# A change to a kernel

A Trainium2 kernel in raw Bass for eight cores. Each change is traced through the code before it is run; then its result is given, and at the end why.

## The inputs

From the reference program:

~~~python
kernel_name = 'mk_seq_postln_d1_jaxref_1024_2b0b7f'
~~~

The reference program's inputs, by name, type and shape, before any split over the cores:

~~~text
L0_attn_x: float32 [4, 4096, 1024]
L0_attn_W_in: float32 [1024, 3072]
L0_attn_b_in: float32 [3072]
L0_attn_k0: float32 [1, 1024, 128]
L0_attn_k1: float32 [1, 1024, 128]
L0_attn_gamma: float32 [1024]
L0_attn_beta: float32 [1024]
L0_attn_W_out: float32 [1024, 1024]
L0_attn_b_out: float32 [1024]
L0_ffn_norm1_w: float32 [1024]
L0_ffn_w1: float32 [4096, 1024]
L0_ffn_act_scale: float32 [1]
L0_ffn_act_bias: float32 [1]
L0_ffn_norm2_w: float32 [4096]
L0_ffn_w2: float32 [1024, 4096]
~~~

## The kernel

This version passes the check below. Parts that the changes do not touch are left out, as marked.

~~~python
import numpy as np
import ml_dtypes
import concourse.bass as bass
import concourse.mybir as mybir
# ... lines 5 to 12 stand in the diff
BFnp = ml_dtypes.bfloat16
D = 1024
OPROJ = 3072
HID = 4096
KS = 128
TILE = 128
NHALO = 2
NT = 16
NALL = NHALO + NT
NW1T = HID // TILE
NW2T = D // TILE
NWELEM = float(HID * D)
# ... lines 25 to 28 left out
def _phase_pair(phase_int, sgn):
    P = np.mod(phase_int, 256).astype(np.int64)
    S = np.asarray(sgn, np.float64).copy()
    quarter = (P % 64 == 0)
    v0 = np.select([P == 0, P == 64, P == 128, P == 192], [0.0, 1.0, 0.0, -1.0])
    S = np.where(quarter, S * v0, S)
    P = np.where(quarter, 64, P)
    return P.astype(np.float32), S.astype(np.float32)
def _host_consts():
# ... lines 38 to 41 left out
    def put(name, phase, sgn):
        P, S = _phase_pair(phase, np.broadcast_to(np.asarray(sgn, np.float64),
                                                  P0.shape))
        c["P_" + name] = P
        c["SGN_" + name] = S
# ... lines 47 to 92 left out
_DMA_LANES = {"DS": 12, "DQ": 6}
_SEMS = (("T", "V", "S", "Q")
         + tuple(f"DS{i}" for i in range(_DMA_LANES["DS"]))
         + tuple(f"DQ{i}" for i in range(_DMA_LANES["DQ"])))
_OWNER = {"T": "tensor", "V": "vector", "S": "scalar", "Q": "gpsimd"}
class Sch:
    def __init__(self):
        self.ops = {e: [] for e in _ENGS}
        self.cnt = {s: 0 for s in _SEMS}
        self.dma_rr = {"DS": 0, "DQ": 0}
    @staticmethod
    def _flat(deps):
        out = []
        def rec(d):
            if not d:
                return
            if isinstance(d, tuple) and len(d) == 2 and isinstance(d[0], str):
                out.append(d)
                return
            for x in d:
# ... lines 113 to 120 stand in the diff
                inc = {"tensor": "T", "vector": "V", "scalar": "S",
                       "gpsimd": "Q", "sync": None}[eng]
        tok = None
        if inc:
            if inc in _DMA_LANES:
                lane = self.dma_rr[inc]
                self.dma_rr[inc] = (lane + 1) % _DMA_LANES[inc]
                sem = f"{inc}{lane}"
                if self.cnt[sem] > 0:
                    deps = deps + ((sem, self.cnt[sem]),)
                self.cnt[sem] += 16
                tok = (sem, self.cnt[sem])
                self.ops[eng].append((fn, deps, sem))
                return tok
            self.cnt[inc] += 1
            tok = (inc, self.cnt[inc])
        self.ops[eng].append((fn, deps, inc))
        return tok
    def barrier(self):
        return tuple((s, v) for s, v in self.cnt.items() if v > 0)
    def replay(self, eng_name, e, sems):
# ... lines 142 to 148 stand in the diff
                    waited[s] = v
            inst = fn(e)
            if inc:
                assert inst is not None
                if inc.startswith("D"):
                    inst.then_inc(sems[inc], 16)
                else:
                    e.maybe_drain_then_inc((sems[inc], 1), fusable=True)
class Arena:
    def __init__(self, nc):
        self.nc = nc
        self.base = (nc.sbuf_base + 31) // 32 * 32
# ... lines 161 to 163 left out
    def alloc(self, name, shape, dtype):
# ... lines 165 to 167 left out
        assert self.cur <= self.total, \
# ... lines 169 to 171 left out
    def push(self):
        self.marks.append(self.cur)
    def pop(self):
        self.cur = self.marks.pop()
def build_nc():
# ... lines 177 to 181 left out
    x_own = din("x_own", [NT * TILE, D])
    x_halo = din("x_halo", [NHALO * TILE, D])
    hm = din("hm", [128, NHALO])
# ... lines 185 to 193 left out
    w1 = din("w1", [HID, D])
    as_i = din("as_i", [1, 1])
    ab_i = din("ab_i", [1, 1])
    nw2_r = din("nw2_r", [1, HID])
    w2 = din("w2", [D, HID])
    for cn, cs, _sd, cdd in _CONST_SPECS:
        din("c_" + cn, cs, cdd)
    out_d = nc.dram_tensor("out", [NT * TILE, D], F32, kind="ExternalOutput").ap()
    taps_d = {}
    for tname, _bk, tshape, tdt in _TAPS:
        taps_d[tname] = nc.dram_tensor(tname, tshape, tdt, kind="ExternalOutput").ap()
    sc_xp = nc.dram_tensor("sc_xp", [NT * TILE, D], BF16, kind="Internal").ap()
    sc_wq1 = nc.dram_tensor("sc_wq1", [HID, D], BF16, kind="Internal").ap()
    sc_wq2 = nc.dram_tensor("sc_wq2", [D, HID], BF16, kind="Internal").ap()
    ar = Arena(nc)
    A = ar.alloc
# ... lines 210 to 214 left out
    for tn in _TRIG_NAMES:
        cst[tn] = A("s_" + tn, [128, 128], _TRIG_SBUF_DT.get(tn, BF16))
    hm_s = A("hm_s", [128, NHALO], F32)
    epsc = A("epsc", [128, 2], F32)
    asab = A("asab", [128, 2], F32)
    mc1b = A("mc1b", [128, 1], F32)
    mc2b = A("mc2b", [128, 1], F32)
# ... lines 222 to 225 left out
    stat = {n: A("st_" + n, [128, 20], F32) for n in
            ("mu1", "m21", "rs1", "nmr1", "mu2", "m22", "rs2", "nmr2",
             "ssq", "amx1", "m1", "k1", "ss2", "amx2", "m2", "k2",
             "mu3", "m23", "rs3", "nmr3", "tmpa", "tmpb", "tmpc")}
    xp_t = [A(f"xp{i}", [128, D], BF16) for i in range(3)]
    out_t = A("outb", [128, D], F32)
# ... lines 232 to 254 left out
    ar.push()
    wqf = [A(f"wqf{i}", [128, HID], F32) for i in range(2)]
    wqb = [A(f"wqb{i}", [128, HID], BF16) for i in range(2)]
    wgt = A("wgt", [128, HID], BF16)
    totb = A("totb", [128, 1], F32)
    thrw = A("thrw", [128, 1], F32)
    nthrw = A("nthrw", [128, 1], F32)
    w_peak = ar.cur
    ar.pop()
    ar.push()
    wq1T = [A(f"wq1T{i}", [128, HID], BF16) for i in range(8)]
    wq2Tc = [A(f"wq2T{i}", [128, D], BF16) for i in range(32)]
# ... lines 267 to 282 stand in the diff
    psum_specs = [("ps_tr", [128, 1024], BF16), ("pj", [128, 1024], F32),
                  ("yc1", [128, 1024], F32), ("yc2", [128, 1024], F32),
                  ("ps_g", [128, 512], F32)]
    from contextlib import ExitStack
    ctx = ExitStack()
    ps = {n: ctx.enter_context(nc.psum_tensor(n, s, d)) for n, s, d in psum_specs}
    sems = {s: ctx.enter_context(nc.semaphore("sem_" + s)) for s in _SEMS}
    for _sn, _st in stat.items():
        sch.op("vector", (lambda st_: lambda e: e.memset(st_[:], 0.0))(_st), (), "V")
    tok_eps = sch.op("vector", lambda e: e.memset(epsc[:, 0:1], 1e-5), (), "V")
    tok_eps = sch.op("vector", lambda e: e.memset(epsc[:, 1:2], 1e-8), (tok_eps,), "V")
    free = {}
    tap_tok = {}
    def F(key):
        a, b = free.get(key), tap_tok.get(key)
        if b is None:
            return a
        return (a, b) if a is not None else b
    def pshalf(name, h):
        return ps[name][:, h * 512:(h + 1) * 512]
    def Fb(name):
        return (F(name + "0"), F(name + "1"))
    def setfree(name, tok):
        free[name + "0"] = tok
        free[name + "1"] = tok
    tok_cst = {}
    for cn, _s, csd, cdd in _CONST_SPECS:
        if cn.startswith("P_") or cn.startswith("SGN_"):
            continue
        if csd != cdd:
            tok_cst[cn] = sch.op("gpsimd", (lambda cn: lambda e: e.dma_start(
                out=cst[cn][:], in_=dram["c_" + cn]))(cn), (), "DQ")
        else:
            tok_cst[cn] = sch.op("sync", (lambda cn: lambda e: e.dma_start(
                out=cst[cn][:], in_=dram["c_" + cn]))(cn), (), "DS")
    _tp = 2.0 * np.pi
    _chi = float(np.float32(_tp / 256.0))
    _clo = float(np.float32(_tp / 256.0 - np.float64(_chi)))
    _thi = float(np.float32(_tp))
# ... lines 322 to 327 stand in the diff
        if _sin_set is None and ACT.Sin in fs:
            _sin_set = _i
# ... lines 330 to 336 stand in the diff
            ins=[], outs=[])))(_sin_set), (), None)
    stage = wf32[0]
    def _tslices(b):
        o = b * 640
        return (stage[:, o:o + 128], stage[:, o + 128:o + 256],
                stage[:, o + 256:o + 384], stage[:, o + 384:o + 512],
                stage[:, o + 512:o + 640])
    prev_gen = None
    prev_bank = [None, None]
    for ti, tn in enumerate(_TRIG_NAMES):
        b = ti % 2
        sP, sG, sA, sB, sC = _tslices(b)
        tokP = sch.op("sync", (lambda tn, sP: lambda e: e.dma_start(
            out=sP, in_=dram["c_P_" + tn]))(tn, sP), (prev_bank[b],), "DS")
        tokS = sch.op("sync", (lambda tn, sG: lambda e: e.dma_start(
            out=sG, in_=dram["c_SGN_" + tn]))(tn, sG), (prev_bank[b],), "DS")
        tg1 = sch.op("vector", (lambda sA, sP: lambda e: e.tensor_scalar(
            sA, sP, _chi, None, OP.mult))(sA, sP), (tokP,), "V")
        tg2 = sch.op("vector", (lambda sB, sP, sA: lambda e: e.scalar_tensor_tensor(
            sB, sP, _clo, sA, OP.mult, OP.add))(sB, sP, sA), (tg1,), "V")
        tg3 = sch.op("vector", (lambda sA, sP: lambda e: e.tensor_scalar(
            sA, sP, 128.5, None, OP.is_gt))(sA, sP), (tg2,), "V")
        tg4 = sch.op("vector", (lambda sC, sA, sB: lambda e: e.scalar_tensor_tensor(
            sC, sA, -_thi, sB, OP.mult, OP.add))(sC, sA, sB), (tg3,), "V")
        tg5 = sch.op("vector", (lambda sB, sA, sC: lambda e: e.scalar_tensor_tensor(
            sB, sA, -_tlo, sC, OP.mult, OP.add))(sB, sA, sC), (tg4,), "V")
        tg6 = sch.op("scalar", (lambda sC, sB: lambda e: e.activation(
            sC, sB, ACT.Sin))(sC, sB), (tg5,), "S")
        prev_gen = sch.op("vector", (lambda tn, sC, sG: lambda e: e.tensor_tensor(
            cst[tn][:], sC, sG, OP.mult))(tn, sC, sG), (tg6, tokS), "V")
        prev_bank[b] = prev_gen
        tok_cst[tn] = prev_gen
    sch.op("scalar", (lambda sid: lambda e: e.add_instruction(
        mybir.InstLoadActFuncSet(
            name=nc.get_next_instruction_name(), act_func_set_id=sid,
            ins=[], outs=[])))(_main_set), (prev_gen,), None)
    tok_hm = sch.op("sync", lambda e: e.dma_start(out=hm_s[:], in_=hm), (), "DS")
    tok_bin = sch.op("sync", lambda e: e.dma_start(
        out=thr_row[0:1, 0:1], in_=as_i), (), "DS")
    tok_abin = sch.op("sync", lambda e: e.dma_start(
        out=thr_row[0:1, 1:2], in_=ab_i), (), "DS")
    tok_ab_mm = sch.op("tensor", lambda e: e.matmul(
        ps["ps_g"][:, 0:2], cst["ones_row_f32"][:], thr_row[0:1, 0:2],
        start=True, stop=True), (tok_bin, tok_abin, tok_cst["ones_row_f32"]), "T")
    tok_asab = sch.op("vector", lambda e: e.tensor_copy(asab[:], ps["ps_g"][:, 0:2]),
                      (tok_ab_mm,), "V")
    free["ps_g"] = tok_asab
# ... lines 384 to 388 left out
    for ki, kd in ((0, k0_t), (1, k1_t)):
        tok_kload = sch.op("sync", (lambda kd: lambda e: e.dma_start(
            out=wf32[0][:, 0:8 * KS].rearrange("p (c k) -> p c k", c=8),
            in_=kd.rearrange("(c p) k -> p c k", p=128)))(kd),
            (F("wf32_0"),) if ki else (prev_gen,), "DS")
        tk_tr = None
        for c in range(8):
            tk_tr = sch.op("tensor", (lambda c: lambda e: e.transpose(
                ps["yc1"][:, c * 128:(c + 1) * 128], wf32[0][:, c * KS:(c + 1) * KS],
                cst["ident_f32"][:]))(c),
                (tok_kload, tok_cst["ident_f32"],
                 Fb("yc1") if c == 0 else None), "T")
        tok_kT = sch.op("vector", lambda e: e.tensor_copy(
            kT_b[:], ps["yc1"][:]), (tk_tr,), "V")
        setfree("yc1", tok_kT)
        free["wf32_0"] = tok_kT
        for tab, mat in (("C", "mc"), ("I", "mi"), ("B", "mb")):
            key = f"K{ki}{tab}"
            tmm = None
            for dc in range(2):
                tmm = sch.op("tensor", (lambda mat, dc: lambda e: e.matmul(
                    pshalf("pj", dc), cst[mat][:], kT_b[:, dc * 512:(dc + 1) * 512],
                    start=True, stop=True))(mat, dc),
                    (tok_kT, tok_cst[mat], F(f"pj{dc}")), "T" if dc == 1 else None)
            tev = sch.op("vector", (lambda key: lambda e: e.tensor_copy(
                Ktab[key][:], ps["pj"][:]))(key), (tmm,), "V")
            setfree("pj", tev)
        tok_k[ki] = tev
    bias_banks = [("pj", 0), ("pj", 1), ("yc1", 0), ("yc1", 1),
                  ("yc2", 0), ("yc2", 1)]
    gamma_s = stat["tmpa"]
    beta_s = stat["tmpb"]
    tok_gl = sch.op("sync", lambda e: e.dma_start(out=gamma_s[:, 0:8], in_=gamma_t), (), "DS")
    tok_bl = sch.op("sync", lambda e: e.dma_start(out=beta_s[:, 0:8], in_=beta_t), (), "DS")
# ... lines 423 to 425 left out
    for c in range(8):
        buf = c % 2
        tok_wdma = sch.op("sync", (lambda c, buf: lambda e: e.dma_start(
            out=wf32[buf][:], in_=W_in[c * 128:(c + 1) * 128, :]))(c, buf),
            prev_wdma[buf] + ((tok_k[1],) if c < 2 else ()), "DS")
# ... lines 431 to 433 left out
        for oc in range(6):
# ... lines 435 to 443 left out
    for oc in range(6):
# ... lines 445 to 459 left out
    def emit_ln_stats(j, srcbuf, pre, eps, deps):
        mu, m2m, rs_, nmr = (stat["mu" + pre], stat["m2" + pre],
# ... lines 462 to 464 left out
        tm2 = sch.op("scalar", (lambda: lambda e: e.activation(
            sq_sink[:, 0:srcbuf.shape[-1]] if False else sq_sink[:],
            srcbuf[:], ACT.Square, accum_out=m2m[:, j:j + 1]))(), deps, "S")
        tmua = sch.op("scalar", (lambda: lambda e: e.activation(
            mu[:, j:j + 1], mu[:, j:j + 1], ACT.Identity, scale=1.0 / D))(), (tmu,), "S")
        tm2a = sch.op("scalar", (lambda: lambda e: e.activation(
            m2m[:, j:j + 1], m2m[:, j:j + 1], ACT.Identity, scale=1.0 / D,
            bias=epsc[:, 0:1]))(), (tm2, tok_eps), "S")
        tmu2 = sch.op("scalar", (lambda: lambda e: e.activation(
            stat["tmpc"][:, j:j + 1], mu[:, j:j + 1], ACT.Square))(), (tmua,), "S")
        tvar = sch.op("vector", (lambda: lambda e: e.tensor_tensor(
            m2m[:, j:j + 1], m2m[:, j:j + 1], stat["tmpc"][:, j:j + 1], OP.subtract))(),
            (tm2a, tmu2), "V")
        trr = sch.op("scalar", (lambda: lambda e: e.activation(
            rs_[:, j:j + 1], m2m[:, j:j + 1], ACT.Ln))(), (tvar,), "S")
        trs = sch.op("scalar", (lambda: lambda e: e.activation(
            rs_[:, j:j + 1], rs_[:, j:j + 1], ACT.Exp, scale=-0.5))(), (trr,), "S")
        tnmr = sch.op("vector", (lambda: lambda e: e.scalar_tensor_tensor(
# ... lines 483 to 491 left out
    tok_xp_dma = [None] * NALL
    def tap(name, key_buf, deps, freekey=None):
        if not _TAPS:
            return
        for tname, bk, _s, _d in _TAPS:
            if bk == name:
                tk = sch.op("sync", (lambda tname, key_buf: lambda e: e.dma_start(
# ... lines 499 to 503 left out
    def emit_xload(j):
        xslot = j % 4
        src = x_halo[j * TILE:(j + 1) * TILE, :] if j < NHALO else \
# ... lines 507 to 509 left out
    def emit_ln1(j):
        xslot = j % 4
        trs, tnmr = emit_ln_stats(j, xr[xslot], "1", 1e-5, (tok_x[j],))
        xnb = j % 2
        tok_xn[j] = sch.op("scalar", (lambda j, xslot, xnb: lambda e: e.activation(
            xn[xnb][:], xr[xslot][:], ACT.Identity,
            bias=stat["nmr1"][:, j:j + 1], scale=stat["rs1"][:, j:j + 1]))(j, xslot, xnb),
# ... lines 517 to 519 left out
    def emit_front(j):
# ... lines 521 to 537 left out
        tmm = None
        for p in range(3):
            bankT = _PROJ_BANKS[p]
            for h in range(2):
                oc = 2 * p + h
                for c in range(8):
                    tmm = sch.op("tensor", (lambda oc, c, h, xnb, bankT: lambda e:
# ... lines 545 to 550 left out
                tmm = sch.op("tensor", (lambda oc, h, bankT: lambda e: e.matmul(
# ... lines 552 to 556 left out
            if j < NHALO and p == 0:
                tev = sch.op("vector", (lambda j, p, pslot, bankT: lambda e:
# ... lines 559 to 562 left out
            else:
                tev = sch.op("vector", (lambda p, pslot, bankT: lambda e:
# ... lines 565 to 571 left out
    def conv_hop(jj, src_bufs, src_toks, gate_buf, gate_off, gate_tok,
                 Kpre, dst_buf, dst_free_key, extra=()):
        tf1 = tf2 = None
        for dc in range(2):
# ... lines 576 to 585 left out
        for dc in range(2):
            tf2 = sch.op("tensor", (lambda dc: lambda e: e.matmul(
# ... lines 588 to 590 left out
            tf2 = sch.op("tensor", (lambda dc: lambda e: e.matmul(
# ... lines 592 to 596 left out
        for pi, (bank, tabk) in enumerate(
                (("yc1", Kpre + "C"), ("yc1", Kpre + "I"),
                 ("yc2", Kpre + "I"), ("yc2", Kpre + "B"))):
# ... lines 600 to 607 left out
        for dc in range(2):
# ... lines 609 to 631 left out
    def emit_conv2_wout(j):
# ... lines 633 to 651 left out
        tmm2 = None
        for oc in range(2):
            for c in range(8):
                tmm2 = sch.op("tensor", (lambda oc, c: lambda e: e.matmul(
# ... lines 656 to 661 left out
            tmm2 = sch.op("tensor", (lambda oc: lambda e: e.matmul(
# ... lines 663 to 676 left out
        xpb = j % 2
        tok_xp = sch.op("scalar", (lambda j, xpb: lambda e: e.activation(
            xp_t[xpb][:], r_buf[:], ACT.Identity,
            bias=stat["nmr2"][:, j:j + 1], scale=stat["rs2"][:, j:j + 1]))(j, xpb),
            (trs2, tnmr2, F(f"xp{xpb}")), "S")
        free["r_buf"] = tok_xp
        tok_xp_dma[j] = sch.op("gpsimd", (lambda j, xpb: lambda e: e.dma_start(
            out=sc_xp[(j - NHALO) * TILE:(j - NHALO + 1) * TILE, :],
            in_=xp_t[xpb][:]))(j, xpb), (tok_xp,), "DQ")
# ... lines 686 to 701 left out
    def wquant(wdram, ntiles, width, wsum, scdram, mc_t, wtcol):
        toks_sum = []
        prev = [F("wqf0"), F("wqf1")]
        for i in range(ntiles):
            buf = i % 2
            td = sch.op("gpsimd", (lambda i, buf: lambda e: e.dma_start(
                out=wqf[buf][:, 0:width], in_=wdram[i * 128:(i + 1) * 128, :]))(i, buf),
                barrierA + ((prev[buf],) if prev[buf] else ()), "DQ")
            ts_ = sch.op("vector", (lambda i, buf: lambda e: e.reduce_sum(
                wsum[:, i:i + 1], wqf[buf][:, 0:width], axis=AX,
                apply_absolute_value=True))(i, buf), (td,), "V")
            prev[buf] = ts_
            toks_sum.append(ts_)
        trow = sch.op("vector", (lambda: lambda e: e.reduce_sum(
            wtot[:, wtcol:wtcol + 1], wsum[:, 0:ntiles], axis=AX))(),
            tuple(toks_sum), "V")
        tap(f"wsum_{wtcol}", wsum, (trow,))
        tap(f"wtot_{wtcol}", wtot, (trow,), freekey="wtot")
        tmm = sch.op("tensor", (lambda: lambda e: e.matmul(
            ps["ps_g"][:, 0:1], cst["ones_sq_f32"][:], wtot[:, wtcol:wtcol + 1],
            start=True, stop=True))(), (trow, F("ps_g"), tok_cst["ones_sq_f32"]), "T")
        tev = sch.op("vector", (lambda: lambda e: e.tensor_copy(
            totb[:], ps["ps_g"][:, 0:1]))(), (tmm, F("totb")), "V")
        free["ps_g"] = tev
        tap(f"totb_{wtcol}", totb, (tev,), freekey="totb")
        tmc = sch.op("vector", (lambda: lambda e: e.tensor_scalar(
            mc_t[:], totb[:], 1.0 / NWELEM, 1e-5, OP.mult, OP.max))(), (tev,), "V")
        free["totb"] = tmc
        tth = sch.op("vector", (lambda: lambda e: e.tensor_scalar(
            thrw[:], mc_t[:], 0.5, None, OP.mult))(), (tmc, F("thrw")), "V")
        tnt = sch.op("vector", (lambda: lambda e: e.tensor_scalar(
            nthrw[:], thrw[:], -1.0, None, OP.mult))(), (tth, F("nthrw")), "V")
# ... lines 734 to 736 left out
        for i in range(ntiles):
            buf = i % 2
            td = sch.op("gpsimd", (lambda i, buf: lambda e: e.dma_start(
                out=wqf[buf][:, 0:width], in_=wdram[i * 128:(i + 1) * 128, :]))(i, buf),
                ((prev_d[buf],) if prev_d[buf] else (toks_sum[-1],)), "DQ")
            tg_ = sch.op("vector", (lambda i, buf: lambda e: e.tensor_scalar(
                wgt[:, 0:width], wqf[buf][:, 0:width], nthrw[:], None,
                OP.is_lt))(i, buf), (td, tnt, F("wgt")), "V")
            tq_ = sch.op("vector", (lambda i, buf: lambda e: e.scalar_tensor_tensor(
                wqb[buf][:, 0:width], wqf[buf][:, 0:width], thrw[:],
                wgt[:, 0:width], OP.is_gt, OP.subtract))(i, buf),
                (tg_, F(f"wqb{buf}")), "V")
            free["wgt"] = tq_
            prev_d[buf] = tq_
            tst = sch.op("sync", (lambda i, buf: lambda e: e.dma_start(
                out=scdram[i * 128:(i + 1) * 128, :], in_=wqb[buf][:, 0:width]))(i, buf),
                (tq_,), "DS")
            free[f"wqb{buf}"] = tst
            tlast = tst
            tstores.append(tst)
# ... lines 757 to 760 left out
        return tuple(tstores)
    tok_wq1 = wquant(w1, NW1T, D, wsum1, sc_wq1, mc1b, 0)
    tok_wq2 = wquant(w2, NW2T, HID, wsum2, sc_wq2, mc2b, 1)
    tap("mc1b", mc1b, tok_wq1)
    tap("mc2b", mc2b, tok_wq2)
    barrierW = sch.barrier()
    tok_wq1T = [None] * 8
    for dc in range(8):
        tok_wq1T[dc] = sch.op("sync", (lambda dc: lambda e: e.dma_start(
            out=wq1T[dc][:], in_=sc_wq1[:, dc * 128:(dc + 1) * 128],
            transpose=True))(dc), barrierW + tok_wq1, "DS")
    for dc in range(8):
        tap(f"wq1T{dc}", wq1T[dc], (tok_wq1T[dc],))
    tok_wq2T = [None] * 32
    for hc in range(32):
        tok_wq2T[hc] = sch.op("sync", (lambda hc: lambda e: e.dma_start(
            out=wq2Tc[hc][:], in_=sc_wq2[:, hc * 128:(hc + 1) * 128],
            transpose=True))(hc), barrierW + tok_wq2, "DS")
    tok_nw1row = sch.op("sync", lambda e: e.dma_start(
        out=t1[0:1, 0:D], in_=nw1_r), barrierW, "DS")
    tok_nw2row = sch.op("sync", lambda e: e.dma_start(
        out=t2f[0:1, 0:HID], in_=nw2_r), barrierW, "DS")
    tok_nwb = {}
    for oc in range(2):
        tm = sch.op("tensor", (lambda oc: lambda e: e.matmul(
            ps["ps_g"][:], cst["ones_row_f32"][:], t1[0:1, oc * 512:(oc + 1) * 512],
            start=True, stop=True))(oc), barrierW + (tok_nw1row, F("ps_g")), "T")
        tok_nwb[oc] = sch.op("vector", (lambda oc: lambda e: e.tensor_copy(
            nw1r[:, oc * 512:(oc + 1) * 512], ps["ps_g"][:]))(oc), (tm,), "V")
        free["ps_g"] = tok_nwb[oc]
    tok_nw1r = tok_nwb[1]
    tok_nw1r_T = tm
    for oc in range(8):
        tm = sch.op("tensor", (lambda oc: lambda e: e.matmul(
            ps["ps_g"][:], cst["ones_row_f32"][:], t2f[0:1, oc * 512:(oc + 1) * 512],
            start=True, stop=True))(oc), (tok_nw2row, F("ps_g")), "T")
        tok_nwb[oc] = sch.op("vector", (lambda oc: lambda e: e.tensor_copy(
            nw2r[:, oc * 512:(oc + 1) * 512], ps["ps_g"][:]))(oc), (tm,), "V")
        free["ps_g"] = tok_nwb[oc]
    tok_nw2r = tok_nwb[7]
# ... lines 801 to 1067 stand in the diff
        def _(e):
            sch.replay("sync", e, sems)
            for s, v in final:
                e.wait_ge(sems[s], v)
        @block.tensor
        def _(e):
            sch.replay("tensor", e, sems)
        @block.vector
        def _(e):
            sch.replay("vector", e, sems)
        @block.scalar
        def _(e):
# ... lines 1080 to 1086 left out
def kernel(L0_attn_x, L0_attn_W_in, L0_attn_b_in, L0_attn_k0, L0_attn_k1,
# ... lines 1088 to 1091 left out
    B, T, _ = x.shape
    consts = _host_consts()
    nc = build_nc()
    shared = {
# ... lines 1096 to 1109 left out
        "nw2_r": np.ascontiguousarray(np.asarray(L0_ffn_norm2_w, np.float32)).reshape(1, HID),
# ... lines 1111 to 1115 left out
    zeros_halo = np.zeros((NHALO * TILE, D), np.float32)
    hm0 = np.zeros((128, NHALO), np.float32)
    hm1 = np.ones((128, NHALO), np.float32)
    in_maps = []
    for core in range(8):
        b, h = core // 2, core % 2
        s = h * (NT * TILE)
        m = dict(shared)
        m["x_own"] = np.ascontiguousarray(x[b, s:s + NT * TILE])
# ... lines 1125 to 1127 left out
        else:
            m["x_halo"] = np.ascontiguousarray(x[b, s - NHALO * TILE:s])
            m["hm"] = hm1
        in_maps.append(m)
    res = run_bass_kernel_spmd(nc, in_maps, core_ids=list(range(8)))
    out = np.empty((B, T, D), res.results[0]["out"].dtype)
    for core in range(8):
        b, h = core // 2, core % 2
        s = h * (NT * TILE)
        out[b, s:s + NT * TILE] = res.results[core]["out"]
    return out
~~~

## The check

Each version is built for the chip and then run in the instruction-level simulator with its race detector on. The run must end, and the outputs must be finite and agree with the reference within bounds. A version can fail by a data race, a semaphore race, a deadlock, NaN or inf, wrong values, a read of memory that it has not written, or a refusal by the build. The simulator fills memory that was never written with NaN and refuses most reads of bytes that still belong to an earlier tile.

## Change 1, to the kernel above

~~~diff
--- before.py
+++ after.py
@@ -5,8 +5,7 @@
 from concourse.bass_utils import run_bass_kernel_spmd
 F32 = mybir.dt.float32
 BF16 = mybir.dt.bfloat16
-I32 = mybir.dt.int32
-U8 = mybir.dt.uint8
+F16 = mybir.dt.float16
 OP = mybir.AluOpType
 ACT = mybir.ActivationFunctionType
 AX = mybir.AxisListType.X
@@ -113,8 +112,8 @@
                 rec(x)
         rec(tuple(deps))
         return tuple(out)
-    def op(self, eng, fn, deps=(), inc=None):
-        deps = self._flat(deps)
+    def op(self, eng, fn, deps=(), inc=None, own=()):
+        deps = self._flat(deps) + tuple(("=" + s, v) for s, v in self._flat(own))
         if _LOCKSTEP:
             deps = self.barrier()
             if inc is None:
@@ -142,7 +141,9 @@
         waited = {}
         for fn, deps, inc in self.ops[eng_name]:
             for s, v in deps:
-                if _OWNER.get(s) == eng_name:
+                if s[0] == "=":
+                    s = s[1:]
+                elif _OWNER.get(s) == eng_name:
                     continue
                 if waited.get(s, 0) < v:
                     e.wait_ge(sems[s], v)
@@ -267,16 +268,17 @@
     nw1r = A("nw1r", [128, D], BF16)
     nw2r = A("nw2r", [128, HID], BF16)
     t1 = A("t1", [128, D], F32)
+    sqj = A("sqj", [128, 1024], BF16)
     xq1 = A("xq1", [128, D], BF16)
-    xq1T = A("xq1T", [128, D], BF16)
-    r1s = A("r1s", [128, 1024], F32)
+    xq1T = [A(f"xq1T{i}", [128, D], BF16) for i in range(2)]
+    r1s = [A(f"r1s{i}", [128, 1024], F32) for i in range(2)]
     t2f = A("t2f", [128, HID], F32)
-    it2s = [A(f"it2s{i}", [128, 1024], I32) for i in range(2)]
-    f2s = [A("f2s0", [128, 1024], BF16)]
-    g2s = [A("g2s0", [128, 1024], BF16)]
-    d2s = [A("d2s0", [128, 1024], BF16)]
-    xq2o = [A(f"xq2o{i}", [128, 1024], BF16) for i in range(3)]
-    xq2Tc = [A(f"xq2Tc{i}", [128, 1024], BF16) for i in range(2)]
+    q16 = [A(f"q16{i}", [128, 1024], F16) for i in range(2)]
+    xq2o = [A(f"xq2o{i}", [128, 1024], BF16) for i in range(2)]
+    xq2Tc = [A(f"xq2Tc{i}", [128, 1024], BF16) for i in range(3)]
+    bnst = A("bnst", [128, 12], F32)
+    mv3 = A("mv3", [128, 2 * NT], F32)
+    ch = A("ch", [128, 8 * 2 * NT], F32)
     b_peak = ar.cur
     ar.pop()
     sch = Sch()
@@ -322,6 +324,7 @@
     _tlo = float(np.float32(_tp - np.float64(_thi)))
     _sin_set = None
     _main_set = None
+    _sqrt_set = None
     from concourse.hw_specs import get_activation_tables
     for _i, _funcs in enumerate(get_activation_tables(nc.m.arch).values()):
         fs = set(_funcs)
@@ -330,7 +333,11 @@
         if _main_set is None and {ACT.Identity, ACT.Square, ACT.Relu,
                                   ACT.Ln, ACT.Exp}.issubset(fs):
             _main_set = _i
+        if _sqrt_set is None and {ACT.Identity, ACT.Square, ACT.Relu,
+                                  ACT.Sqrt}.issubset(fs):
+            _sqrt_set = _i
     assert _sin_set is not None and _main_set is not None
+    assert _sqrt_set is not None
     sch.op("scalar", (lambda sid: lambda e: e.add_instruction(
         mybir.InstLoadActFuncSet(
             name=nc.get_next_instruction_name(), act_func_set_id=sid,
@@ -801,267 +808,196 @@
     free["t1"] = tok_nw1r_T
     for _k in range(4):
         free[f"t2f{_k}"] = tm
-    def quant_round(dst_bf, src, m_col, itbuf, fbuf, gbuf, dbuf, width, deps,
-                    levels=1):
-        tcast = sch.op("scalar", (lambda: lambda e: e.activation(
-            itbuf[:, 0:width], src[:, 0:width], ACT.Identity, scale=m_col))(),
-            deps, "S")
-        tf = sch.op("vector", (lambda: lambda e: e.scalar_tensor_tensor(
-            fbuf[:, 0:width], src[:, 0:width], m_col, itbuf[:, 0:width],
-            OP.mult, OP.subtract))(), (tcast,), "V")
-        tabs = sch.op("scalar", (lambda: lambda e: e.activation(
-            dbuf[:, 0:width], fbuf[:, 0:width], ACT.Abs))(), (tf,), "S")
-        tsgn = sch.op("scalar", (lambda: lambda e: e.activation(
-            fbuf[:, 0:width], fbuf[:, 0:width], ACT.Sign))(), (tabs,), "S")
-        tn = sch.op("vector", (lambda: lambda e: e.tensor_scalar(
-            gbuf[:, 0:width], dbuf[:, 0:width], 0.5, None, OP.is_gt))(), (tabs,), "V")
-        for lv in range(1, levels):
-            tn = sch.op("vector", (lambda lv: lambda e: e.scalar_tensor_tensor(
-                gbuf[:, 0:width], dbuf[:, 0:width], 0.5 + lv, gbuf[:, 0:width],
-                OP.is_gt, OP.add))(lv), (tn,), "V")
-        td_ = sch.op("vector", (lambda: lambda e: e.tensor_tensor(
-            dbuf[:, 0:width], fbuf[:, 0:width], gbuf[:, 0:width], OP.mult))(),
-            (tn, tsgn), "V")
-        tq_ = sch.op("vector", (lambda: lambda e: e.tensor_tensor(
-            dst_bf[:, 0:width], itbuf[:, 0:width], dbuf[:, 0:width], OP.add))(),
-            (td_,), "V")
-        return tq_, tf
-    def rms_quant_chain(t, pre, ss_src_tok, amax_tok, mcb, nelem):
-        ssn, amx, mcol, kcol = (stat["ss" + pre] if ("ss" + pre) in stat else stat["ssq"],
-                                stat["amx" + pre], stat["m" + pre], stat["k" + pre])
-        ta = sch.op("scalar", (lambda: lambda e: e.activation(
-            stat["tmpa"][:, t:t + 1], ssn[:, t:t + 1], ACT.Identity,
-            scale=1.0 / nelem, bias=epsc[:, 1:2]))(), (ss_src_tok, tok_eps), "S")
-        tb = sch.op("scalar", (lambda: lambda e: e.activation(
-            stat["tmpb"][:, t:t + 1], stat["tmpa"][:, t:t + 1], ACT.Ln))(), (ta,), "S")
-        trs = sch.op("scalar", (lambda: lambda e: e.activation(
-            stat["tmpa"][:, t:t + 1], stat["tmpb"][:, t:t + 1], ACT.Exp,
-            scale=-0.5))(), (tb,), "S")
-        tc = sch.op("vector", (lambda: lambda e: e.tensor_tensor(
-            stat["tmpc"][:, t:t + 1], amx[:, t:t + 1], stat["tmpa"][:, t:t + 1],
-            OP.mult))(), (trs, amax_tok), "V")
-        tc2 = sch.op("vector", (lambda: lambda e: e.tensor_scalar(
-            stat["tmpc"][:, t:t + 1], stat["tmpc"][:, t:t + 1], 1e-5, None, OP.max))(),
-            (tc,), "V")
-        trc0 = sch.op("scalar", (lambda: lambda e: e.activation(
-            stat["tmpb"][:, t:t + 1], stat["tmpc"][:, t:t + 1], ACT.Ln))(), (tc2,), "S")
-        trc = sch.op("scalar", (lambda: lambda e: e.activation(
-            stat["tmpb"][:, t:t + 1], stat["tmpb"][:, t:t + 1], ACT.Exp,
-            scale=-1.0))(), (trc0,), "S")
-        tm_ = sch.op("vector", (lambda: lambda e: e.scalar_tensor_tensor(
-            mcol[:, t:t + 1], stat["tmpb"][:, t:t + 1], 127.0, stat["tmpa"][:, t:t + 1],
-            OP.mult, OP.mult))(), (trc, F("stm" + pre)), "V")
-        tk_ = sch.op("vector", (lambda: lambda e: e.scalar_tensor_tensor(
-            kcol[:, t:t + 1], stat["tmpc"][:, t:t + 1], 1.0 / 127.0, mcb,
-            OP.mult, OP.mult))(), (tc2, F("stk" + pre)), "V")
-        return tm_, tk_
+    sch.op("scalar", (lambda sid: lambda e: e.add_instruction(
+        mybir.InstLoadActFuncSet(
+            name=nc.get_next_instruction_name(), act_func_set_id=sid,
+            ins=[], outs=[])))(_sqrt_set), barrierW, None)
+    def ch_col(t, pre, i):
+        o = (t * 2 + pre) * 8 + i
+        return ch[:, o:o + 1]
+    def quantise(dst, src, m_col, q16b, m_tok, src_tok, q16_key, dst_key):
+        ta = sch.op("vector", lambda e: e.tensor_scalar(
+            q16b[:], src, m_col, 1536.0, OP.mult, OP.add),
+            (src_tok, F(q16_key)), "V", own=(m_tok,))
+        tb = sch.op("vector", lambda e: e.tensor_scalar(
+            dst[:], q16b[:], -1536.0, None, OP.add), (ta, F(dst_key)), "V")
+        free[q16_key] = tb
+        return ta, tb
+    def scale_chain(t, pre, ss_col, amax_col, n, mc_col, ss_tok, amax_tok):
+        std, rs, c, ic = (ch_col(t, pre, i) for i in range(4))
+        m, k = ch_col(t, pre, 4), ch_col(t, pre, 5)
+        t_std = sch.op("scalar", lambda e: e.activation(
+            std, ss_col, ACT.Sqrt, scale=1.0 / n, bias=epsc[:, 1:2]),
+            (ss_tok, tok_eps), "S", own=(ss_tok,))
+        t_rs = sch.op("vector", lambda e: e.reciprocal(rs, std), (t_std,), "V")
+        t_c = sch.op("vector", lambda e: e.tensor_scalar(
+            c, amax_col, rs, 1e-5, OP.mult, OP.max), (amax_tok,), "V", own=(t_rs, amax_tok))
+        t_ic = sch.op("vector", lambda e: e.reciprocal(ic, c), (), "V", own=(t_c,))
+        t_m = sch.op("vector", lambda e: e.tensor_scalar(
+            m, ic, rs, 127.0, OP.mult, OP.mult), (), "V", own=(t_ic,))
+        t_k = sch.op("vector", lambda e: e.tensor_scalar(
+            k, c, mc_col, 1.0 / 127.0, OP.mult, OP.mult), (), "V")
+        return m, k, t_m, t_k
     tok_out_dma = []
-    itp = [0]
-    Fst = {}
-    Sst = {}
-    def emit_stageF(t):
+    S1 = {}
+    S2 = {}
+    n16 = [0]
+    def emit_xp_load(t):
         xpb = t % 3
-        d = {"xpb": xpb}
-        tok_xpl = sch.op("sync", (lambda t, xpb: lambda e: e.dma_start(
-            out=xp_t[xpb][:], in_=sc_xp[t * TILE:(t + 1) * TILE, :]))(t, xpb),
-            (F(f"xp{xpb}"), tok_xp_dma[t + NHALO]), "DS")
-        tss = sch.op("scalar", (lambda t, xpb: lambda e: e.activation(
-            t1[:], xp_t[xpb][:], ACT.Square,
-            accum_out=stat["ssq"][:, t:t + 1]))(t, xpb),
-            (tok_xpl, F("t1")), "S")
-        tt1 = sch.op("vector", (lambda xpb: lambda e: e.tensor_tensor(
-            t1[:], xp_t[xpb][:], nw1r[:], OP.mult))(xpb),
-            (tss, tok_xpl, tok_nw1r), "V")
-        tam = sch.op("vector", (lambda t: lambda e: e.reduce_max(
-            stat["amx1"][:, t:t + 1], t1[:], axis=AX,
-            apply_absolute_value=True))(t), (tt1,), "V")
-        tm1, tk1 = rms_quant_chain(t, "1", tss, tam, mc1b[:], D)
-        d["tk1"] = tk1
-        tq1, _tf1 = quant_round(xq1, t1, stat["m1"][:, t:t + 1],
-                                it2s[itp[0]], xq1, g2s[0], d2s[0], 1024,
-                                (tm1, tt1, F("xq1"), F(f"it{itp[0]}")),
-                                levels=3)
-        free[f"it{itp[0]}"] = tq1
-        itp[0] ^= 1
-        free["t1"] = tq1
-        trq1 = []
-        for c in range(8):
-            trq1.append(sch.op("sync", (lambda c: lambda e: e.dma_start(
-                out=xq1T[:, c * 128:(c + 1) * 128],
-                in_=xq1[:, c * 128:(c + 1) * 128], transpose=True))(c),
-                (tq1, F("xq1T") if c == 0 else None), "DS"))
-        d["trq1"] = trq1
-        free["xq1"] = tuple(trq1)
-        return d
-    def emit_chunkSV(tp_, k):
-        tq2, tf2 = quant_round(
-            xq2o[k % 3], t2f[:, k * 1024:(k + 1) * 1024],
-            stat["m2"][:, tp_:tp_ + 1], it2s[itp[0]], f2s[0], g2s[0],
-            d2s[0], 1024,
-            (Sst[tp_]["tok_t2"][k], Sst[tp_]["tm2"], F(f"it{itp[0]}"),
-             F(f"xq2o{k % 3}")), levels=6)
-        free[f"it{itp[0]}"] = tq2
-        itp[0] ^= 1
-        free[f"t2f{k}"] = tf2
-        return tq2
-    def emit_superstrip(t, ss):
-        tmm = [None, None]
+        S1[t] = {"ld": sch.op("sync", lambda e: e.dma_start(
+            out=xp_t[xpb][:], in_=sc_xp[t * TILE:(t + 1) * TILE, :]),
+            (F(f"xp{xpb}"), tok_xp_dma[t + NHALO]) + (barrierW if t < 3 else ()), "DS")}
+    def emit_quant1(t):
+        xpb = t % 3
+        d = S1[t]
+        tss = sch.op("scalar", lambda e: e.activation(
+            sqj[:], xp_t[xpb][:], ACT.Square, accum_out=stat["ssq"][:, t:t + 1]),
+            (d["ld"],), "S")
+        tt1 = sch.op("vector", lambda e: e.tensor_tensor(
+            t1[:], xp_t[xpb][:], nw1r[:], OP.mult), (d["ld"], tok_nw1r, F("t1")), "V")
+        tam = sch.op("vector", lambda e: e.reduce_max(
+            stat["amx1"][:, t:t + 1], t1[:], axis=AX, apply_absolute_value=True), (tt1,), "V")
+        m, k, t_m, t_k = scale_chain(t, 0, stat["ssq"][:, t:t + 1], stat["amx1"][:, t:t + 1],
+                                     D, mc1b[:], tss, tam)
+        h = n16[0] % 2
+        n16[0] += 1
+        ta, tq = quantise(xq1, t1[:], m, q16[h], t_m, tt1, f"q16{h}", "xq1")
+        free["t1"] = ta
+        b = t % 2
+        d["xT"] = sch.op("sync", lambda e: e.dma_start(
+            out=xq1T[b][:].rearrange("p (j r) -> p j r", j=8), in_=xq1[:], transpose=True),
+            (tq, F(f"xq1T{b}")), "DS")
+        free["xq1"] = d["xT"]
+        d["k"], d["tk"] = k, t_k
+    def emit_up(t, c):
+        bank = ("pj", "yc2")[c % 2]
+        b = t % 2
+        tmm = None
         for h in range(2):
             for dc in range(8):
-                tmm[h] = sch.op("tensor",
-                    (lambda ss, dc, h: lambda e: e.matmul(
-                        pshalf("pj", h), xq1T[:, dc * 128:(dc + 1) * 128],
-                        wq1T[dc][:, ss * 1024 + h * 512:
-                                   ss * 1024 + (h + 1) * 512],
-                        start=(dc == 0), stop=(dc == 7)))(ss, dc, h),
-                    (Fst[t]["trq1"][dc],
-                     F(f"pj{h}") if dc == 0 else None,
+                tmm = sch.op("tensor", (lambda dc, h: lambda e: e.matmul(
+                    pshalf(bank, h), xq1T[b][:, dc * 128:(dc + 1) * 128],
+                    wq1T[dc][:, c * 1024 + h * 512:c * 1024 + (h + 1) * 512],
+                    start=(dc == 0), stop=(dc == 7)))(dc, h),
+                    (S1[t]["xT"], F(f"{bank}{h}") if dc == 0 else None,
                      tok_wq1T[dc] if t == 0 else None),
                     "T" if dc == 7 else None)
-        trel = sch.op("scalar", (lambda t: lambda e: e.activation(
-            r1s[:], ps["pj"][:], ACT.Relu,
-            scale=stat["k1"][:, t:t + 1]))(t),
-            (tmm[0], tmm[1], Fst[t]["tk1"], F("r1s")), "S")
-        setfree("pj", trel)
-        tsq = sch.op("scalar", (lambda: lambda e: e.activation(
-            r1s[:], r1s[:], ACT.Square))(), (trel,), "S")
-        th2 = sch.op("scalar", (lambda ss: lambda e: e.activation(
-            t2f[:, ss * 1024:(ss + 1) * 1024], r1s[:], ACT.Identity,
-            scale=asab[:, 0:1], bias=asab[:, 1:2]))(ss),
-            (tsq, tok_asab if t == 0 else None, F(f"t2f{ss}")), "S")
-        free["r1s"] = th2
-        if ss == 3:
-            free["xq1T"] = tmm[1]
-        return th2
-    def emit_chunkT(tp_, k, tq2):
-        kb = k % 2
-        ko = k % 3
-        trk = []
-        for c in range(8):
-            trk.append(sch.op("sync", (lambda c, kb, ko: lambda e: e.dma_start(
-                out=xq2Tc[kb][:, c * 128:(c + 1) * 128],
-                in_=xq2o[ko][:, c * 128:(c + 1) * 128],
-                transpose=True))(c, kb, ko),
-                (tq2, F(f"xq2Tc{kb}") if c == 0 else None), "DS"))
-        tmm2 = None
+        if c == 3:
+            free[f"xq1T{b}"] = tmm
+        rb = c % 2
+        trel = sch.op("scalar", lambda e: e.activation(
+            r1s[rb][:], ps[bank][:], ACT.Relu, scale=S1[t]["k"]),
+            (tmm, S1[t]["tk"]), "S")
+        setfree(bank, trel)
+        sch.op("scalar", lambda e: e.activation(r1s[rb][:], r1s[rb][:], ACT.Square), (), "S")
+        seg = t2f[:, c * 1024:(c + 1) * 1024]
+        ta = sch.op("scalar", lambda e: e.activation(
+            seg, r1s[rb][:], ACT.Identity, scale=asab[:, 0:1], bias=asab[:, 1:2]),
+            (tok_asab if t == 0 else None, F(f"t2f{c}")), "S")
+        tss = sch.op("scalar", lambda e: e.activation(
+            sqj[:], seg, ACT.Square, accum_out=stat["ss2"][:, 16 + c:17 + c]), (F("ss2"),), "S")
+        tt = sch.op("vector", lambda e: e.tensor_tensor(
+            seg, seg, nw2r[:, c * 1024:(c + 1) * 1024], OP.mult),
+            (tss, tok_nw2r if t == 0 else None), "V")
+        tam = sch.op("vector", lambda e: e.reduce_max(
+            stat["amx2"][:, 16 + c:17 + c], seg, axis=AX, apply_absolute_value=True), (tt,), "V")
+        S2.setdefault(t, {"ss": [], "t": [], "am": []})
+        S2[t]["ss"].append(tss)
+        S2[t]["t"].append(tt)
+        S2[t]["am"].append(tam)
+    def emit_quant2(t):
+        d = S2[t]
+        ss, am = stat["ss2"][:, t:t + 1], stat["amx2"][:, t:t + 1]
+        tssc = sch.op("vector", lambda e: e.reduce_sum(ss, stat["ss2"][:, 16:20], axis=AX),
+                      tuple(d["ss"]), "V")
+        free["ss2"] = tssc
+        tamc = sch.op("vector", lambda e: e.reduce_max(am, stat["amx2"][:, 16:20], axis=AX),
+                      (), "V", own=(d["am"][3],))
+        m, k, t_m, t_k = scale_chain(t, 1, ss, am, HID, mc2b[:], tssc, tamc)
+        d["k"], d["tk"], d["xT"] = k, t_k, []
+        for c in range(4):
+            h = n16[0] % 2
+            n16[0] += 1
+            ta, tq = quantise(xq2o[c % 2], t2f[:, c * 1024:(c + 1) * 1024], m, q16[h],
+                              t_m, d["t"][c], f"q16{h}", f"xq2o{c % 2}")
+            free[f"t2f{c}"] = ta
+            tx = sch.op("sync", (lambda c: lambda e: e.dma_start(
+                out=xq2Tc[c % 3][:].rearrange("p (j r) -> p j r", j=8), in_=xq2o[c % 2][:],
+                transpose=True))(c), (tq, F(f"xq2Tc{c % 3}")), "DS")
+            free[f"xq2o{c % 2}"] = tx
+            d["xT"].append(tx)
+    def emit_down(t, c):
+        tmm = None
         for oc in range(2):
             for q in range(8):
-                tmm2 = sch.op("tensor",
-                    (lambda k, q, oc, kb: lambda e: e.matmul(
-                        pshalf("yc1", oc),
-                        xq2Tc[kb][:, q * 128:(q + 1) * 128],
-                        wq2Tc[k * 8 + q][:, oc * 512:(oc + 1) * 512],
-                        start=(k == 0 and q == 0),
-                        stop=(k == 3 and q == 7),
-                        skip_group_check=True))(k, q, oc, kb),
-                    (trk[q],
-                     tok_wq2T[k * 8 + q] if tp_ == 0 and oc == 0 else None,
-                     F(f"yc1{oc}") if (k == 0 and q == 0) else None),
+                tmm = sch.op("tensor", (lambda q, oc: lambda e: e.matmul(
+                    pshalf("yc1", oc), xq2Tc[c % 3][:, q * 128:(q + 1) * 128],
+                    wq2Tc[c * 8 + q][:, oc * 512:(oc + 1) * 512],
+                    start=(c == 0 and q == 0), stop=(c == 3 and q == 7),
+                    skip_group_check=True))(q, oc),
+                    (S2[t]["xT"][c],
+                     tok_wq2T[c * 8 + q] if t == 0 and oc == 0 else None,
+                     F(f"yc1{oc}") if (c == 0 and q == 0) else None),
                     "T" if (oc == 1 and q == 7) else None)
-        free[f"xq2Tc{kb}"] = tmm2
-        free[f"xq2o{ko}"] = tuple(trk)
-        return tmm2
-    def emit_stat_chunk(t, k, th2_tok):
-        tss2 = sch.op("scalar", (lambda k: lambda e: e.activation(
-            t1[:], t2f[:, k * 1024:(k + 1) * 1024], ACT.Square,
-            accum_out=stat["ss2"][:, 16 + k:17 + k]))(k),
-            (th2_tok, F("t1")), "S")
-        tt2 = sch.op("vector", (lambda k: lambda e: e.tensor_tensor(
-            t2f[:, k * 1024:(k + 1) * 1024],
-            t2f[:, k * 1024:(k + 1) * 1024],
-            nw2r[:, k * 1024:(k + 1) * 1024], OP.mult))(k),
-            (tss2, tok_nw2r if t == 0 else None), "V")
-        tam2 = sch.op("vector", (lambda k: lambda e: e.reduce_max(
-            stat["amx2"][:, 16 + k:17 + k],
-            t2f[:, k * 1024:(k + 1) * 1024], axis=AX,
-            apply_absolute_value=True))(k), (tt2,), "V")
-        return tss2, tt2, tam2
-    def emit_stats(t, tok_sc):
-        d = {}
-        tok_ss2 = [x[0] for x in tok_sc]
-        tok_t2 = [x[1] for x in tok_sc]
-        tok_am2 = [x[2] for x in tok_sc]
-        tssc = sch.op("vector", (lambda t: lambda e: e.reduce_sum(
-            stat["ss2"][:, t:t + 1], stat["ss2"][:, 16:20], axis=AX))(t),
-            tuple(tok_ss2), "V")
-        tamc = sch.op("vector", (lambda t: lambda e: e.reduce_max(
-            stat["amx2"][:, t:t + 1], stat["amx2"][:, 16:20], axis=AX))(t),
-            tuple(tok_am2), "V")
-        tm2, tk2 = rms_quant_chain(t, "2", tssc, tamc, mc2b[:], HID)
-        d["tm2"], d["tk2"] = tm2, tk2
-        d["tok_t2"] = tok_t2
-        return d
-    emit_taps = None
-    Fst[0] = None
-    for t in range(NT + 1):
-        if t == 0:
-            Fst[0] = emit_stageF(0)
-        tok_sc = [None] * 4
-        tq2s = {}
-        tmm2_last = None
-        for k in range(6):
-            if t >= 1 and k < 4:
-                tq2s[k] = emit_chunkSV(t - 1, k)
-            if t < NT and 1 <= k <= 4:
-                th2_tok = emit_superstrip(t, k - 1)
-                tok_sc[k - 1] = emit_stat_chunk(t, k - 1, th2_tok)
-            if t >= 1 and k >= 2:
-                tmm2_last = emit_chunkT(t - 1, k - 2, tq2s[k - 2])
+        free[f"xq2Tc{c % 3}"] = tmm
+        S2[t]["mm"] = tmm
+    def emit_sum(t):
+        xpb = t % 3
+        tev = sch.op("vector", lambda e: e.scalar_tensor_tensor(
+            out_t[:], ps["yc1"][:], S2[t]["k"], xp_t[xpb][:], OP.mult, OP.add),
+            (S2[t]["mm"], F("outb")), "V", own=(S2[t]["tk"],))
+        setfree("yc1", tev)
+        free[f"xp{xpb}"] = tev
+        for h in range(2):
+            tbn = sch.op("vector", (lambda h: lambda e: e.bn_stats(
+                bnst[:, h * 6:(h + 1) * 6], out_t[:, h * 512:(h + 1) * 512]))(h), (), "V")
+        mu, var = mv3[:, 2 * t:2 * t + 1], mv3[:, 2 * t + 1:2 * t + 2]
+        tag = sch.op("vector", lambda e: e.bn_aggr(mv3[:, 2 * t:2 * t + 2], bnst[:]),
+                     (), "V", own=(tbn,))
+        S2[t]["mv"] = (mu, var, tag)
+    def emit_norm(t):
+        mu, var, tag = S2[t]["mv"]
+        std, rs, nmr = (stat[n][:, t:t + 1] for n in ("m23", "rs3", "nmr3"))
+        tsd = sch.op("scalar", lambda e: e.activation(
+            std, var, ACT.Sqrt, bias=epsc[:, 0:1]), (tag, tok_eps), "S")
+        trs = sch.op("vector", lambda e: e.reciprocal(rs, std), (tsd,), "V")
+        tnm = sch.op("vector", lambda e: e.scalar_tensor_tensor(
+            nmr, mu, -1.0, rs, OP.mult, OP.mult), (), "V", own=(trs,))
+        tout = sch.op("scalar", lambda e: e.activation(
+            out_t[:], out_t[:], ACT.Identity, bias=nmr, scale=rs), (tnm,), "S")
+        tdma = sch.op("sync", lambda e: e.dma_start(
+            out=out_d[t * TILE:(t + 1) * TILE, :], in_=out_t[:]), (tout,), "DS")
+        free["outb"] = tdma
+        tok_out_dma.append(tdma)
+    emit_xp_load(0)
+    emit_xp_load(1)
+    emit_quant1(0)
+    for s in range(NT + 2):
+        t, p, o = s, s - 1, s - 2
+        if 0 <= p < NT:
+            emit_quant2(p)
+        if 0 <= o < NT:
+            emit_sum(o)
         if t < NT:
-            Sst[t] = emit_stats(t, tok_sc)
+            emit_up(t, 0)
+            emit_up(t, 1)
+        if 0 <= o < NT:
+            emit_norm(o)
+        if t + 2 < NT:
+            emit_xp_load(t + 2)
+        if 0 <= p < NT:
+            emit_down(p, 0)
         if t + 1 < NT:
-            Fst[t + 1] = emit_stageF(t + 1)
-        if t >= 1:
-            tp_ = t - 1
-            pxpb = tp_ % 3
-            ev3 = sch.op("vector", (lambda tp_, pxpb: lambda e:
-                e.scalar_tensor_tensor(out_t[:], ps["yc1"][:],
-                                       stat["k2"][:, tp_:tp_ + 1],
-                                       xp_t[pxpb][:], OP.mult, OP.add))(tp_, pxpb),
-                (tmm2_last, Sst[tp_]["tk2"], F("outb")), "V")
-            setfree("yc1", ev3)
-            free[f"xp{pxpb}"] = ev3
-        if t >= 1:
-            tp_ = t - 1
-            tmu3 = sch.op("vector", (lambda tp_: lambda e: e.reduce_sum(
-                stat["mu3"][:, tp_:tp_ + 1], out_t[:], axis=AX))(tp_), (ev3,), "V")
-            tm23 = sch.op("scalar", (lambda tp_: lambda e: e.activation(
-                t1[:], out_t[:], ACT.Square,
-                accum_out=stat["m23"][:, tp_:tp_ + 1]))(tp_),
-                (ev3, F("t1")), "S")
-            tmua = sch.op("scalar", (lambda tp_: lambda e: e.activation(
-                stat["mu3"][:, tp_:tp_ + 1], stat["mu3"][:, tp_:tp_ + 1],
-                ACT.Identity, scale=1.0 / D))(tp_), (tmu3,), "S")
-            tm2a = sch.op("scalar", (lambda tp_: lambda e: e.activation(
-                stat["m23"][:, tp_:tp_ + 1], stat["m23"][:, tp_:tp_ + 1],
-                ACT.Identity, scale=1.0 / D, bias=epsc[:, 0:1]))(tp_),
-                (tm23, tok_eps), "S")
-            tmu2 = sch.op("scalar", (lambda tp_: lambda e: e.activation(
-                stat["tmpc"][:, tp_:tp_ + 1], stat["mu3"][:, tp_:tp_ + 1],
-                ACT.Square))(tp_), (tmua,), "S")
-            tvar = sch.op("vector", (lambda tp_: lambda e: e.tensor_tensor(
-                stat["m23"][:, tp_:tp_ + 1], stat["m23"][:, tp_:tp_ + 1],
-                stat["tmpc"][:, tp_:tp_ + 1], OP.subtract))(tp_),
-                (tm2a, tmu2), "V")
-            trr = sch.op("scalar", (lambda tp_: lambda e: e.activation(
-                stat["rs3"][:, tp_:tp_ + 1], stat["m23"][:, tp_:tp_ + 1],
-                ACT.Ln))(tp_), (tvar,), "S")
-            trs3 = sch.op("scalar", (lambda tp_: lambda e: e.activation(
-                stat["rs3"][:, tp_:tp_ + 1], stat["rs3"][:, tp_:tp_ + 1],
-                ACT.Exp, scale=-0.5))(tp_), (trr,), "S")
-            tnmr3 = sch.op("vector", (lambda tp_: lambda e: e.scalar_tensor_tensor(
-                stat["nmr3"][:, tp_:tp_ + 1], stat["mu3"][:, tp_:tp_ + 1], -1.0,
-                stat["rs3"][:, tp_:tp_ + 1], OP.mult, OP.mult))(tp_),
-                (trs3, tmua), "V")
-            tout = sch.op("scalar", (lambda tp_: lambda e: e.activation(
-                out_t[:], out_t[:], ACT.Identity,
-                bias=stat["nmr3"][:, tp_:tp_ + 1],
-                scale=stat["rs3"][:, tp_:tp_ + 1]))(tp_), (trs3, tnmr3), "S")
-            tdma = sch.op("sync", (lambda tp_: lambda e: e.dma_start(
-                out=out_d[tp_ * TILE:(tp_ + 1) * TILE, :], in_=out_t[:]))(tp_),
-                (tout,), "DS")
-            free["outb"] = tdma
-            tok_out_dma.append(tdma)
+            emit_quant1(t + 1)
+        if t < NT:
+            emit_up(t, 2)
+        if 0 <= p < NT:
+            emit_down(p, 1)
+        if t < NT:
+            emit_up(t, 3)
+        if 0 <= p < NT:
+            emit_down(p, 2)
+            emit_down(p, 3)
     final = sch.barrier()
     with nc.Block() as block:
         @block.sync
~~~

### Trace

1. Hunks in order.
   - Imports: I32 and U8 go, F16 comes.
   - `op` gains `own`, stored as "="-prefixed deps. `replay` strips the prefix and waits even on the engine's own semaphore.
   - Arena: `sqj`, two `xq1T`, two `r1s`, two `q16`, two `xq2o`, three `xq2Tc`, `bnst`, `mv3` and `ch`. The old `it2s/f2s/g2s/d2s` go.
   - `_sqrt_set` is looked up, and a table load is added on scalar behind `barrierW`.
   - The final phase is rewritten: `quantise`, `scale_chain`, `emit_xp_load`, `emit_quant1`, `emit_up`, `emit_quant2`, `emit_down`, `emit_sum`, `emit_norm`, and a loop `for s in range(NT + 2)`. It uses PSUM `pj`, `yc2` and `yc1`, the SBUF ring `xp_t` (three slots, not touched by the diff) and the DS lanes.

2. Space, per partition, from `xq1T` on.
   - Old: 2048 + 4096 + 8192 + 6144 + 6144 + 4096 = 30720 bytes, with `t2f` left out of both sums.
   - New: 4096 + 8192 + 4096 + 4096 + 6144 + 48 + 128 + 1024 = 27824, plus `sqj` 2048, giving 29872.
   - These tensors shrink by 848 bytes, so space is no issue.

3. `own` in `replay`: `if s[0] == "=": s = s[1:]`, then the usual `waited` test. No semaphore name begins with "=", and the value waited for comes from an earlier op of the same list or from another engine. No self-wait on a later value appears.

4. Does `scale_chain` read a [P,1] pointer scalar before it lands? The Trainium skill's VectorE page warns that such a scalar is read stale when no semaphore separates two consecutive ops. `t_c` carries `own=(t_rs, amax_tok)`, `t_ic` has `own=(t_c,)`, and `t_m` has `own=(t_ic,)`. In `quantise`, `m_col` has `own=(m_tok,)`. `emit_sum` has `own=(S2[t]["tk"],)`, and `nmr` has `own=(trs,)`. Each pointer scalar is covered by its wait.

5. Numbers in `quantise`. `src * m + 1536` lies within 1409 to 1663, where fp16 has unit spacing, so the store rounds to an integer; subtracting 1536 gives integers up to 127, exact in bf16. `m` is 127·rs/c with c = max(amax·rs, 1e-5), the old formula. The arithmetic holds.

6. First writes into aliased phase memory. Scalar's new table load waits on `barrierW`, so `sqj` and `r1s` come after it. Vector's first `t1` write waits on `d["ld"]`, a DMA that carries `barrierW` for t < 3, and also on `F("t1")`. The `xq1T` DMA waits on `tq`. These are ordered.

7. PSUM in `emit_up`: chunks alternate `pj` and `yc2`, each half one 2 KiB bank. `start` waits on `F(f"{bank}{h}")`, set by `setfree(bank, trel)`. In `emit_down`, `yc1` waits at c = 0 for `tev` of `emit_sum`. At step s, `emit_sum(s-2)` is emitted before `emit_down(s-1, 0)`, so that token is the right one.

8. `t2f`: quant2(p) sets `free[f"t2f{c}"] = ta` before `emit_up(p+1, c)` takes it. `ss2` columns 16 to 19 are guarded by `free["ss2"] = tssc`. `xq1T[b]` for tile t+1 waits on the last matmul of tile t-1. `xq2Tc[0]` for c = 3 waits on whatever token it holds at emission in quant2, and this is where order matters. At c = 3 of tile p, the DMA refills slot 0, which c = 0 of the same tile has just filled, while `emit_down(p, 0)` is emitted later in the step. `F("xq2Tc0")` then holds a matmul of tile p-1 (or None for p = 0).

9. Followed for p = 0, s = 1: quant2(0) issues transposes to slots 0, 1, 2 and 0. The fourth waits on `tq` of chunk 3 and on `F("xq2Tc0")`, which is None. `emit_down(0, 0)` waits only on `S2[0]["xT"][0]` and reads `xq2Tc[0]`. No line makes the fourth transpose wait for those matmuls, or the matmuls for the fourth transpose: its DS lane is a different one. PE also reads slot 0 for chunk 3 later, under its own wait. The write and the c = 0 reads are unordered: a data race.

10. The same question for the `xp_t` ring, slot t % 3. Tile t is loaded at step t-2, read by quant1 at step t-1, and read again by `emit_sum` at step t+2. At s = 1, `emit_xp_load(3)` targets slot 0. Tile 0's sum, which reads `xp_t[0]`, is only emitted at s = 2, and `free["xp0"]` is set there. `F("xp0")` at s = 1 is an old token from the earlier phase. Load 3 therefore does not wait for `emit_sum(0)`.

11. Is `emit_sum(0)` ordered after load 3 by another path? Its waits are tile 0's last `mm`, `F("outb")` and the own `tk`. Vector first waits for load 3 in `emit_quant1(3)` at s = 2, after the sum. At s = 2, quant2(1) makes vector wait on later transposes. The DMA page says completion is not FIFO per issuing engine. In practice load 3 would usually land first, giving tile 0 the residual of tile 3. A middle trip repeats it: at s = 8, load 10 writes slot 1 while tile 7's sum comes at s = 9.

12. Remaining places. `emit_norm` writes `out_t` in place after `tnm`, and the next sum waits on the output DMA through `F("outb")`. `bn_aggr` waits on `own=(tbn,)`. The single 3-D `transpose=True` DMA replaces eight 2-D ones; the Trainium skill does not say how the builder treats that form, so nothing is rested on it.

13. Weighing. Two ring slots are rewritten with no wait for their last reader: `xq2Tc[0]` by chunk 3 against `emit_down(p, 0)`, and `xp_t[t % 3]` by load t+3 against `emit_sum(t)`. Both occur from s = 1 on. Wrong values would follow, but the unordered access is what the race detector should meet first. The forecast is a data race. A refusal of the new transpose form is a lesser possibility.

Verdict before the run: it fails with a data race (chance of passing: 3 in 100).

### Result

The version failed with a data race.

~~~text
RaceCondition: Single-core race (core 0)
WRITE(xq2Tc0_192) without proper synchronization with prior op READ(xq2Tc0_192) which is PE instruction #2246, but this WRITE is only synchronized with PE instructions through #2213. The current op is SDMA packets on HWDGE queue of SP (qSPDynamicHW) engines 0,1,2,3,4,5,6,7,8,9,10,11,12,13,14,15 (#131 on engine 0).
Prior Instruction I-3642 :  PE Matmult out=[dt.float32@yc1_set:[[1024, 128], [1, 512]]] in=[dt.bfloat16@wq2T0_146_set:[[1024, 128], [1, 512]], dt.bfloat16@xq2Tc0_192_set:[[1024, 128], [1, 128]]] start_tensor_calc=True stop_tensor_calc=False tile_size=(128, 128) tile_position=(0, 0) 
Current Instruction I-529 :  SP DmaTransposeAnt out=[dt.bfloat16@xq2Tc0_192_set:[[1024, 128], [128, 8], [1, 128]]] in=[dt.bfloat16@xq2o1_191_set:[[1024, 128], [1, 1024]]] tile_src_rows=16 tile_src_cols=128  update:S[sem_DS11]+=16
~~~

## Trying a fix

Step 9 found it: I-529 refills `xq2Tc0` from `xq2o1`, chunk 3, synchronized with PE only through #2213, while I-3642, PE #2246, reads the slot. Chunk 3's transpose must follow `emit_down(p, 0)`. Step 10's `xp_t` slip is mended by loading after `emit_sum`.

~~~diff
--- before.py
+++ after.py
@@ -906,4 +906,11 @@
         S2[t]["t"].append(tt)
         S2[t]["am"].append(tam)
+    def emit_tr2(t, c):
+        d = S2[t]
+        tx = sch.op("sync", lambda e: e.dma_start(
+            out=xq2Tc[c % 3][:].rearrange("p (j r) -> p j r", j=8), in_=xq2o[c % 2][:],
+            transpose=True), (d["tq"][c], F(f"xq2Tc{c % 3}")), "DS")
+        free[f"xq2o{c % 2}"] = tx
+        d["xT"].append(tx)
     def emit_quant2(t):
         d = S2[t]
@@ -915,5 +922,5 @@
                       (), "V", own=(d["am"][3],))
         m, k, t_m, t_k = scale_chain(t, 1, ss, am, HID, mc2b[:], tssc, tamc)
-        d["k"], d["tk"], d["xT"] = k, t_k, []
+        d["k"], d["tk"], d["xT"], d["tq"] = k, t_k, [], []
         for c in range(4):
             h = n16[0] % 2
@@ -922,9 +929,7 @@
                               t_m, d["t"][c], f"q16{h}", f"xq2o{c % 2}")
             free[f"t2f{c}"] = ta
-            tx = sch.op("sync", (lambda c: lambda e: e.dma_start(
-                out=xq2Tc[c % 3][:].rearrange("p (j r) -> p j r", j=8), in_=xq2o[c % 2][:],
-                transpose=True))(c), (tq, F(f"xq2Tc{c % 3}")), "DS")
-            free[f"xq2o{c % 2}"] = tx
-            d["xT"].append(tx)
+            d["tq"].append(tq)
+            if c < 3:
+                emit_tr2(t, c)
     def emit_down(t, c):
         tmm = None
@@ -971,5 +976,4 @@
         tok_out_dma.append(tdma)
     emit_xp_load(0)
-    emit_xp_load(1)
     emit_quant1(0)
     for s in range(NT + 2):
@@ -984,8 +988,9 @@
         if 0 <= o < NT:
             emit_norm(o)
-        if t + 2 < NT:
-            emit_xp_load(t + 2)
+        if t + 1 < NT:
+            emit_xp_load(t + 1)
         if 0 <= p < NT:
             emit_down(p, 0)
+            emit_tr2(p, 3)
         if t + 1 < NT:
             emit_quant1(t + 1)
~~~

Chunk 3's transpose now takes the token of `emit_down(p, 0)`, and each load into an `xp_t` slot takes the token of the sum that last read it. Both tokens exist at emission, and every wait names an earlier operation, so no cyclic wait arises. The buffers and the space stay as they were. The remaining risk is a second fault behind the first, in the statistics or in the values of the wide transposes; it weighs less than the evidence for a pass. Chance of passing: 84 in 100.

The patched version passed the check.

The pass confirms that the two moves together give an order the check accepts; no run tested either alone, and the patched version was not run on a chip. The patch cures both faults. It gives up loads two tiles ahead and chunk 3's transpose overlapping `emit_down(p, 0)`. "Each load into an `xp_t` slot takes the token of the sum" is false for loads 0 to 2, which have no earlier sum.

## Why change 1 failed

The deciding rule comes from the code: `F` gives the token held at emission, so it guards a refill only if its slot's last reader was emitted first and had set the token. Before the change `emit_chunkT` issued a chunk's transposes and matmuls in one call and then set the slot's token. Tile t+1 was loaded at step t, after the sum of tile t-2 had been emitted. A chip can be harmed too: chunk 0's matmuls could read chunk 3's data, since the Trainium skill's overview says that engines run in parallel and unsynchronised access is a real hazard.

The trace in hindsight. The forecast was right. Step 9 decided it, after step 8 saw that `F("xq2Tc0")` holds only an older token. One phrase is too strong: step 9 says that `emit_down(0, 0)` waits only on `S2[0]["xT"][0]`, but its matmuls also take `tok_wq2T[c * 8 + q]` for t = 0 and `F(f"yc1{oc}")`. Neither wait concerns the fourth transpose, so the conclusion holds.

The runs settle step 12's doubt about the single 3-D transpose: the message shows it built and running, and the patched version keeps the form and passes.

The second fault, steps 10 and 11, follows from the failing code, but no message shows it. The patched version lacks it: `emit_xp_load(t + 1)` follows `emit_sum(o)`, and (t+1) % 3 equals (t-2) % 3, so `free[f"xp{xpb}"] = tev` guards the load from tile 3 on. Step 11's remark that load 3 "would usually land first" is a guess.

Step 10's earlier-phase token rests partly on left-out lines, but the missing wait does not.

To carry over. When a reworked pipeline guards ring slots with a token looked up at emission, check for each refill that the call emitting the slot's last reader, and setting its token, comes earlier in the program. Test in particular a loop with more chunks than slots, and a load moved ahead of a late reader.
